# A change to a kernel

A Trainium2 kernel in Tile. Each change is traced through the code before it is run; then its result is given, and at the end why.

## The inputs

From the reference program:

~~~python
kernel_name = 'mk_decoder_preln_d2_seqx_r4_5f9f77'
~~~

The reference program's inputs, by name, type and shape:

~~~text
x: float32 [8, 112, 512]
ctx_2048: float32 [8, 375, 512]
mask_BxS2_ik0: int32 [8, 375]
mask_BxS2_bk0: bool [8, 375]
L0_attn_wq: float32 [512, 512]
L0_attn_bq: float32 [512]
L0_attn_wk: float32 [512, 512]
L0_attn_bk: float32 [512]
L0_attn_wv: float32 [512, 512]
L0_attn_bv: float32 [512]
L0_attn_wo: float32 [512, 512]
L0_attn_bo: float32 [512]
L0_xattn_Wq: float32 [512, 512]
L0_xattn_bq: float32 [512]
L0_xattn_Wk: float32 [512, 512]
L0_xattn_bk: float32 [512]
L0_xattn_Wv: float32 [512, 512]
L0_xattn_bv: float32 [512]
L0_xattn_Wo: float32 [512, 512]
L0_xattn_bo: float32 [512]
L0_xattn_ln_gamma: float32 [512]
L0_xattn_ln_beta: float32 [512]
L0_xattn_residual_scale: float32 []
L0_ffn_ln1_w: float32 [512]
L0_ffn_ln2_w: float32 [512]
L0_ffn_Wq: float32 [512, 4096]
L0_ffn_Wk: float32 [512, 512]
L0_ffn_Wv: float32 [512, 512]
L0_ffn_Wo: float32 [4096, 512]
L0_ffn_Wr: float32 [512, 32]
L0_ffn_expert_bias: float32 [32]
L0_ffn_Wg: float32 [32, 512, 256]
L0_ffn_Wu: float32 [32, 512, 256]
L0_ffn_Wd: float32 [32, 256, 512]
L0_ffn_Wsg: float32 [512, 256]
L0_ffn_Wsu: float32 [512, 256]
L0_ffn_Wsd: float32 [256, 512]
L1_attn_Wq: float32 [512, 512]
L1_attn_Wk: float32 [512, 512]
L1_attn_Wv: float32 [512, 512]
L1_attn_Wo: float32 [512, 512]
L1_attn_learnable_bias: float32 [32, 256]
L1_attn_softmax_offset: float32 [32]
L1_xattn_norm_w: float32 [512]
L1_xattn_wq: float32 [512, 512]
L1_xattn_wk: float32 [512, 512]
L1_xattn_wv: float32 [512, 512]
L1_xattn_wo: float32 [512, 512]
L1_xattn_wg: float32 [512, 512]
L1_ffn_w_gate: float32 [2048, 512]
L1_ffn_w_up: float32 [2048, 512]
L1_ffn_w_down: float32 [512, 2048]
~~~

## The kernel

This version passes the check below. Parts that the changes do not touch are left out, as marked.

~~~python
from contextlib import ExitStack, contextmanager
import numpy as np
import concourse.bass as bass
import concourse.tile as tile
from concourse import mybir
from concourse._compat import with_exitstack
from concourse.masks import make_causal_mask, make_identity
FP = mybir.dt.float32
BF = mybir.dt.bfloat16
U8 = mybir.dt.uint8
I32 = mybir.dt.int32
AF = mybir.ActivationFunctionType
ALU = mybir.AluOpType
AX = mybir.AxisListType
PSUM = bass.MemoryType.PSUM
P = 128
B, S, D = 8, 112, 512
S2 = 375
NT = B * S
NTT = NT // P
HALF = NT // 2
HB = B // 2
KC = D // P
NKC = 3
KEYS = S2 // NKC
TAIL = 96
EARLY = S2 - TAIL
NEXP, NI, TOPK = 32, 256, 8
NBLK_MIN = NT * TOPK // P
NBLK = (NT * TOPK - NEXP) // P + NEXP
NWB = 4
BLOCKS_AT_ONCE = 4
NEG = -1.0e30
STRUCK = -3.0e38
LAG = 5
@with_exitstack
def decoder(ctx: ExitStack, tc: tile.TileContext, a, out: bass.AP):
    nc = tc.nc
    V, A, G = nc.vector, nc.scalar, nc.gpsimd
    const = ctx.enter_context(tc.tile_pool(name="const", bufs=1))
    xp = ctx.enter_context(tc.tile_pool(name="xp", bufs=1))
    wp = ctx.enter_context(tc.tile_pool(name="wp", bufs=6))
    act = ctx.enter_context(tc.tile_pool(name="act", bufs=1))
    sm = ctx.enter_context(tc.tile_pool(name="sm", bufs=3))
    work = [None]
    ps = ctx.enter_context(tc.tile_pool(name="ps", bufs=2, space=PSUM))
    @contextmanager
    def phase(name):
# ... lines 49 to 62 stand in the diff
    def load_w(src, name):
        w = wp.tile([P, 4, 512], FP, tag="w", name=name)
        nc.sync.dma_start(w, src)
        return w
    def load_row(pool, src, name):
        r = pool.tile([P, src.shape[-1]], FP, tag=name, name=name)
        nc.sync.dma_start(r, src.partition_broadcast(P))
        return r
    cols = const.tile([P, 28], FP, tag="cols", name="cols")
    nc.sync.dma_start(cols, a["cols"])
    bq0, bk0, bq1, bk1, ln1w, ln2w, normw = (cols[:, 4 * i : 4 * i + 4] for i in range(7))
    shape_consts = const.tile([P, 4 * S + P + 12], FP, tag="shape_consts", name="shape_consts")
    nc.sync.dma_start(shape_consts, a["shape_consts"])
    cos0, sin0, cos1, sin1 = (shape_consts[:, i * S : (i + 1) * S] for i in range(4))
    rot1 = shape_consts[:, 4 * S : 4 * S + P]
    mask4 = shape_consts[:, 4 * S + P : 4 * S + P + 4]
    mask8 = shape_consts[:, 4 * S + P + 4 : 4 * S + P + 12]
    ident = const.tile([P, P], FP, tag="ident", name="ident")
    make_identity(nc, ident)
    causal = const.tile([S, S], FP, tag="causal", name="causal")
    make_causal_mask(nc, causal, NEG)
    eps5 = const.tile([P, 1], FP, tag="eps5", name="eps5")
    G.memset(eps5, 1e-5)
    eps6 = const.tile([P, 1], FP, tag="eps6", name="eps6")
    G.memset(eps6, 1e-6)
    causal4 = causal.unsqueeze(1).to_broadcast([S, 4, S])
    def rsqrt(dst, src, eps, scale=1.0):
        A.activation(dst, src, AF.Sqrt, bias=eps, scale=scale)
        V.reciprocal(dst, dst)
    def row_stats(mv, src):
        st = sm.tile([P, 6], FP, tag="bn", name="bn")
        V.bn_stats(st, src)
        V.bn_aggr(mv, st)
    def layernorm_scales(src):
        mv = sm.tile([P, NTT, 2], FP, tag="mv", name="mv")
        for t in range(NTT):
            row_stats(mv[:, t, :], src[t])
        rstd = sm.tile([P, NTT], FP, tag="rstd", name="rstd")
        rsqrt(rstd, mv[:, :, 1], eps5)
        return mv, rstd
    def normed(dst, src, mv, rstd, t):
        V.tensor_scalar(dst, src, mv[:, t, 0:1], rstd[:, t : t + 1], ALU.subtract, ALU.mult)
    def transpose_tile(hT, src, t, weight=None):
        tp = tp_ps()
        for c in range(KC):
            nc.tensor.transpose(tp[:, c * P : (c + 1) * P], src[:, c * P : (c + 1) * P], ident)
        dst = hT[:, :, t * P : (t + 1) * P]
        tpv = tp.rearrange("p (c q) -> p c q", c=KC)
        if weight is None:
            A.copy(dst, tpv)
        else:
            V.tensor_tensor(dst, tpv, weight.unsqueeze(2).to_broadcast([P, KC, P]), ALU.mult)
    def layernorm_T(hT):
        mv, rstd = layernorm_scales(x)
        for t in range(NTT):
            xn = work[0].tile([P, D], FP, tag="xn", name="xn")
            normed(xn, x[t], mv, rstd, t)
            transpose_tile(hT, xn, t)
    def rmsnorm_T(hT, src, weight, eps):
        ss = sm.tile([P, NTT], FP, tag="ss", name="ss")
        for t in range(NTT):
            sq = work[0].tile([P, D], FP, tag="xn", name="sq")
            A.activation(sq, src[t], AF.Square, accum_out=ss[:, t : t + 1])
        rstd = sm.tile([P, NTT], FP, tag="rstd", name="rstd")
        rsqrt(rstd, ss, eps, scale=1.0 / D)
        for t in range(NTT):
            xn = work[0].tile([P, D], FP, tag="xn", name="xn")
# ... lines 130 to 133 left out
    def matmul_k(dst, lhs, rhs, n=KC):
        for k in range(n):
            nc.tensor.matmul(dst, lhs(k), rhs(k), start=(k == 0), stop=(k == n - 1))
    def project_T(hT, w, c, half):
        pp = mm_ps()
# ... lines 139 to 144 left out
    def project_T_all(dst, hT, w, bias=None):
# ... lines 146 to 160 left out
    def value_tile(rows, nh, dh, tag, chunks=1):
        va = work[0].tile([P, chunks, nh, dh + 1], FP, tag=tag, name=tag)
        G.memset(va[:rows, :, :, dh : dh + 1], 1.0)
        return va
    def softmax_exp(s, mx):
        V.tensor_tensor(s, s, mx.unsqueeze(2).to_broadcast(list(s.shape)), ALU.subtract)
        A.activation(s, s, AF.Exp)
    def transpose_probs(s, tag):
        tp = tp_ps()
        for j in range(4):
            nc.tensor.transpose(tp[:S, j * S : (j + 1) * S], s[:, j, :], ident[:S, :S])
        pT = work[0].tile([S, 4, S], FP, tag=tag, name=tag, bufs=3)
# ... lines 173 to 176 left out
    def attention_out(oT, b, po, dh, nh, rec):
        on = work[0].tile([S, D], FP, tag="on", name="on")
# ... lines 179 to 184 left out
        tp = tp_ps()
        for c in range(KC):
            nc.tensor.transpose(tp[:, c * S : (c + 1) * S], on[:, c * P : (c + 1) * P], ident[:S, :S])
        A.copy(
            oT[:, :, b * S : (b + 1) * S], tp[:, : KC * S].rearrange("p (c q) -> p c q", c=KC)
# ... lines 190 to 192 left out
    def project_rows(hT, w, t, n=KC):
        pp = mm_ps()
        matmul_k(pp, lambda k: hT[:, k, t * P : (t + 1) * P], lambda k: w[:, k, :], n)
        return pp
    def self_values(hT, w, b, va, nh, dh, bias=None):
        pp = mm_ps()
        matmul_k(pp[:S, :], lambda k: hT[:, k, b * S : (b + 1) * S], lambda k: w[:, k, :])
        src = pp[:S, :].rearrange("p (h e) -> p h e", e=dh)
        if bias is None:
            V.tensor_copy(va[:S, 0, :, :dh], src)
        else:
            V.tensor_tensor(
                va[:S, 0, :, :dh], src, bias[:S, :].rearrange("p (h e) -> p h e", e=dh), ALU.add
            )
    def l0_self_attention():
        wq, wk_, wv, wo = (load_w(a[n], n) for n in ("a0_wq", "a0_wk", "a0_wv", "a0_wo"))
        with phase("a0") as p0:
# ... lines 210 to 213 left out
            for t in range(NTT):
                G.tensor_tensor(x[t], x[t], bo, ALU.add)
            qT = p0.tile([P, KC, NT], FP, tag="qT", name="qT")
            kT = p0.tile([P, KC, NT], FP, tag="kT", name="kT")
            oT = p0.tile([P, KC, NT], FP, tag="oT", name="oT")
            project_T_all(qT, hT, wq, bq0)
            project_T_all(kT, hT, wk_, bk0)
            for b in range(B):
                va = value_tile(S, 16, 32, "va")
                self_values(hT, wv, b, va, 16, 32, bv)
                kbd = work[0].tile([P, KC, 4, S], FP, tag="kbd", name="kbd")
                probs = []
                for c in range(KC):
                    block_diagonal(kbd[:, c], kT[:, c, b * S : (b + 1) * S], mask4, 4)
                    sc = sc_ps()
                    nc.tensor.matmul(
                        sc[:S, : 4 * S], qT[:, c, b * S : (b + 1) * S],
                        kbd[:, c].rearrange("p j q -> p (j q)"), start=True, stop=True,
                    )
                    s = work[0].tile([S, 4, S], FP, tag="s", name="s", bufs=4)
                    V.scalar_tensor_tensor(
                        s, sc[:S, : 4 * S].rearrange("p (j q) -> p j q", j=4),
                        32.0**-0.5, causal4, ALU.mult, ALU.add,
                    )
                    mx = sm.tile([S, 4], FP, tag="mx", name="mx")
                    V.tensor_reduce(mx, s, AX.X, ALU.max)
                    softmax_exp(s, mx)
                    probs.append(s)
                po = o_ps()
                for c in range(KC):
                    pT = transpose_probs(probs[c], "pT")
                    for j in range(4):
                        h = 4 * c + j
                        nc.tensor.matmul(
                            po[:S, h // 8, h % 8 * 33 : h % 8 * 33 + 33], pT[:, j, :],
                            va[:S, 0, h, :], start=True, stop=True,
                        )
                rec = sm.tile([S, 16], FP, tag="rec", name="rec")
                V.reciprocal(rec.rearrange("p (g h) -> p g h", g=2), sums_of(po, 32, 16))
                attention_out(oT, b, po, 32, 16, rec)
            for t in range(NTT):
# ... lines 255 to 261 stand in the diff
            pp = mm_ps()
            matmul_k(pp[:, :S2], lambda k: wk_[:, k, c * P : (c + 1) * P], lambda k: cT[:, k, :])
            if bias is None:
                A.copy(kT[:, c, :], pp[:, :S2])
            else:
                A.activation(kT[:, c, :], pp[:, :S2], AF.Identity, bias=bias[:, c : c + 1])
        return kT, cT
    def context_values(cT, wv, bias):
        va = value_tile(KEYS, 16, 32, "vax", NKC)
        for kc in range(NKC):
            pp = mm_ps()
            matmul_k(
                pp[:KEYS, :], lambda k: cT[:, k, kc * KEYS : (kc + 1) * KEYS], lambda k: wv[:, k, :]
            )
            src = pp[:KEYS, :].rearrange("p (h e) -> p h e", e=32)
            if bias is None:
                V.tensor_copy(va[:KEYS, kc, :, :32], src)
            else:
                V.tensor_tensor(
                    va[:KEYS, kc, :, :32], src,
                    bias[:KEYS, :].rearrange("p (h e) -> p h e", e=32), ALU.add,
                )
        return va
    def context_average(po, c, pT, va):
        for j in range(4):
            h = 4 * c + j
            for kc in range(NKC):
                nc.tensor.matmul(
                    po[:S, h // 8, h % 8 * 33 : h % 8 * 33 + 33], pT[:, kc, j, :],
                    va[:KEYS, kc, h, :], start=(kc == 0), stop=(kc == NKC - 1),
                )
    def any_early():
        with tc.tile_pool(name="early", bufs=1) as tmp:
            return counted_early(tmp)
    def counted_early(tmp):
        mi = tmp.tile([KEYS, B, NKC], I32, tag="em", name="em")
        nc.sync.dma_start(mi.rearrange("p b k -> p (b k)"), a["c0_mask"])
        mf = tmp.tile([KEYS, B, NKC], FP, tag="emf", name="emf")
        V.tensor_copy(mf, mi)
        V.tensor_scalar(mf, mf, 0.5, None, ALU.is_gt)
        G.affine_select(
            out=mf[:, :, NKC - 1], in_=mf[:, :, NKC - 1], compare_op=ALU.is_gt, fill=0.0,
            base=KEYS - TAIL, pattern=[[0, B]], channel_multiplier=-1,
        )
        rows = tmp.tile([KEYS, 1], FP, tag="emr", name="emr")
        V.tensor_reduce(rows, mf.rearrange("p b k -> p (b k)"), AX.X, ALU.add)
        one = tmp.tile([KEYS, 1], FP, tag="emo", name="emo")
        G.memset(one, 1.0)
        pp = sc_ps()
        nc.tensor.matmul(pp[:1, :1], rows, one, start=True, stop=True)
        n0 = const.tile([1, 1], I32, tag="en0", name="en0")
        V.tensor_copy(n0, pp[:1, :1])
        m1 = tmp.tile([1, B, S2], U8, tag="em1", name="em1")
        nc.sync.dma_start(m1.rearrange("p b k -> p (b k)"), a["c1_mask"])
        f1 = tmp.tile([1, B, EARLY], FP, tag="em1f", name="em1f")
        V.tensor_copy(f1, m1[:, :, :EARLY])
        r1 = tmp.tile([1, 1], FP, tag="em1r", name="em1r")
        V.tensor_reduce(r1, f1.rearrange("p b k -> p (b k)"), AX.X, ALU.add)
# ... lines 320 to 322 left out
    def tail_contexts(pool, extra=0):
        cT = pool.tile([P, B, KC, TAIL + extra], FP, tag="cTt", name="cTt")
        for b in range(B):
            nc.sync.dma_start(cT[:, b, :, :TAIL], a["ctxT"][b][:, :, EARLY:])
        return cT
    def tail_keys(kT, cT, wk_, bias):
        for half in range(2):
            bs = slice(half * HB, (half + 1) * HB)
            for c in range(KC):
                pp = mm_ps()
                matmul_k(
                    pp[:, : HB * TAIL], lambda k: wk_[:, k, c * P : (c + 1) * P],
                    lambda k: cT[:, bs, k, :TAIL],
                )
                src = pp[:, : HB * TAIL].rearrange("p (b k) -> p b k", b=HB)
                if bias is None:
                    A.copy(kT[:, c, bs, :], src)
                else:
                    A.activation(kT[:, c, bs, :], src, AF.Identity, bias=bias[:, c : c + 1])
    def tail_average(po, c, pT, va, rows):
        for j in range(4):
            h = 4 * c + j
            nc.tensor.matmul(
                po[:S, h // 8, h % 8 * 33 : h % 8 * 33 + 33], pT[:rows, j, :], va[:rows, h, :],
                start=True, stop=True,
            )
    def l0_cross_attention(early):
        wq, wk_, wv, wo = (load_w(a[n], n) for n in ("c0_wq", "c0_wk", "c0_wv", "c0_wo"))
        with phase("c0") as p0:
            bv = load_row(p0, a["c0_bv"], "bv")
            bo = load_row(p0, a["c0_bo"], "bo")
            gamma = load_row(p0, a["c0_gamma"], "gamma")
            beta = load_row(p0, a["c0_beta"], "beta")
            rs = load_row(p0, a["c0_rs"], "rs")
            V.tensor_scalar(rs, rs, 0.0, 0.3, ALU.max, ALU.min)
            V.tensor_scalar_mul(bo, bo, rs)
            def mask_terms(src, rows, n, name):
                mi = p0.tile([rows, n], I32, tag=f"{name}i", name=f"{name}i")
                with nc.allow_non_contiguous_dma(reason="one word of each key"):
                    nc.sync.dma_start(mi, src)
                mf = p0.tile([rows, n], FP, tag=f"{name}f", name=f"{name}f")
                V.tensor_copy(mf, mi)
                V.tensor_scalar(mf, mf, 0.5, None, ALU.is_gt)
                mbias = p0.tile([rows, n], FP, tag=f"{name}b", name=f"{name}b")
                V.tensor_scalar(mbias, mf, -1.0, 50.0, ALU.add, ALU.mult)
                mscale = p0.tile([rows, n], FP, tag=f"{name}s", name=f"{name}s")
                V.tensor_scalar_mul(mscale, mf, 32.0**-0.5)
                return mbias, mscale
# ... lines 371 to 383 stand in the diff
            def finish(b, po):
                den = sm.tile([S, 16], FP, tag="den", name="den")
                V.tensor_scalar_mul(
                    den.rearrange("p (g h) -> p g h", g=2), sums_of(po, 32, 16), 1.0 + 1e-8
                )
                rec = sm.tile([S, 16], FP, tag="rec", name="rec")
                V.reciprocal(rec, den)
                attention_out(oT, b, po, 32, 16, rec)
            def from_last_keys(stay):
                mbias, mscale = mask_terms(
# ... lines 394 to 423 stand in the diff
                        sc = sc_ps()
                        nc.tensor.matmul(
                            sc[:TAIL, : 4 * S], kT[:, c, b, :],
                            qbd[:, c].rearrange("p j q -> p (j q)"), start=True, stop=True,
                        )
                        pT = work[0].tile([TAIL + 1, 4, S], FP, tag="pTt", name="pTt", bufs=3)
                        e = pT[:TAIL].rearrange("p j q -> p (j q)")
                        V.tensor_scalar(e, sc[:TAIL, : 4 * S], -lim, lim, ALU.max, ALU.min)
                        A.activation(e, e, AF.Exp, bias=mbias[:, b : b + 1],
                                     scale=mscale[:, b : b + 1])
                        A.activation(pT[TAIL:].rearrange("p j q -> p (j q)"), far[TAIL:, :], AF.Exp)
                        if pending is not None:
                            tail_average(po, *pending, va, TAIL + 1)
                        pending = c, pT
                    tail_average(po, *pending, va, TAIL + 1)
                    finish(b, po)
            def from_all_keys():
# ... lines 441 to 447 stand in the diff
                    for c in range(KC):
                        pT = work[0].tile([KEYS, NKC, 4, S], FP, tag="pTx", name="pTx")
                        for kc in range(NKC):
                            i = b * NKC + kc
                            sc = sc_ps()
                            nc.tensor.matmul(
                                sc[:KEYS, : 4 * S], kT[:, c, kc * KEYS : (kc + 1) * KEYS],
                                qbd[:, c].rearrange("p j q -> p (j q)"), start=True, stop=True,
                            )
                            e = pT[:, kc].rearrange("p j q -> p (j q)")
                            V.tensor_scalar(e, sc[:KEYS, : 4 * S], -lim, lim, ALU.max, ALU.min)
                            A.activation(e, e, AF.Exp, bias=mbias[:, i : i + 1],
                                         scale=mscale[:, i : i + 1])
                        if pending is not None:
                            context_average(po, *pending, va)
                        pending = c, pT
                    context_average(po, *pending, va)
                    finish(b, po)
            by_early(early, "c0", from_last_keys, from_all_keys)
            mv = sm.tile([P, NTT, 2], FP, tag="mv", name="mv")
            delta = [p0.tile([P, D], FP, tag=f"d{t}", name=f"d{t}") for t in range(NTT)]
            for t in range(NTT):
                pp = project_rows(oT, wo, t)
                V.scalar_tensor_tensor(delta[t], pp, rs, bo, ALU.mult, ALU.add)
                row_stats(mv[:, t, :], delta[t])
            rstd = sm.tile([P, NTT], FP, tag="rstd", name="rstd")
            rsqrt(rstd, mv[:, :, 1], eps5)
            for t in range(NTT):
                normed(delta[t], delta[t], mv, rstd, t)
                G.tensor_tensor(delta[t], delta[t], gamma, ALU.mult)
                V.tensor_tensor(x[t], x[t], delta[t], ALU.add)
    def by_early(early, name, last_keys, all_keys):
        n = nc.values_load(early[0:1, 0:1], min_val=0, max_val=B * S2)
        outer = work[0]
        with tc.If(n < 1) as no_early:
            with tc.tile_pool(name=f"{name}s", bufs=1) as stay, tc.tile_pool(name=f"{name}t", bufs=2) as w:
                work[0] = w
                last_keys(stay)
        with no_early.Else():
            with tc.tile_pool(name=f"{name}a", bufs=2) as w:
                work[0] = w
                all_keys()
        work[0] = outer
    def l0_block():
        with tc.tile_pool(name="y", bufs=1) as yp:
            y = [yp.tile([P, D], FP, tag=f"y{t}", name=f"y{t}") for t in range(NTT)]
# ... lines 494 to 500 left out
    def rope_halves(dst, pp):
        src = pp.rearrange("p (b q) -> p b q", q=S)
        qc = work[0].tile([P, HB, S], FP, tag="qc", name="qc")
        V.tensor_tensor(qc, src, cos0.unsqueeze(1).to_broadcast([P, HB, S]), ALU.mult)
        qs = work[0].tile([P, HB, S], FP, tag="qs", name="qs")
        for lo, hi in ((0, 64), (64, 0)):
            V.tensor_tensor(
                qs[lo : lo + 64], src[hi : hi + 64],
                sin0[lo : lo + 64].unsqueeze(1).to_broadcast([64, HB, S]), ALU.mult,
            )
        G.tensor_tensor(dst.rearrange("p (b q) -> p b q", q=S), qc, qs, ALU.add)
    def l0_block_attention(y):
        wk_, wv = load_w(a["f0_wk"], "f0_wk"), load_w(a["f0_wv"], "f0_wv")
        with phase("f0") as p0:
            hT = new_hT()
            rmsnorm_T(hT, y, ln1w, eps5)
            kT = p0.tile([P, 4, NT], FP, tag="kT", name="kT")
            v = p0.tile([S, B, D], FP, tag="v", name="v")
            def new_queries(hg):
                qT = p0.tile([P, 4, NT], FP, tag="qT", name="qT", bufs=2)
# ... lines 521 to 527 left out
            qT, wq = new_queries(0)
# ... lines 529 to 534 left out
            def probabilities(hg, qT, b):
                sc = sc_ps()
                tok = slice(b * S, (b + 1) * S)
                for j in range(4):
                    nc.tensor.matmul(
                        sc[:S, j * S : (j + 1) * S], qT[:, j, tok], kT[:, hg // 2, tok],
                        start=True, stop=True,
                    )
                s = work[0].tile([S, 4, S], FP, tag="s", name="s", bufs=4)
                V.scalar_tensor_tensor(
                    s, sc[:S, : 4 * S].rearrange("p (j q) -> p j q", j=4),
                    128.0**-0.5, causal4, ALU.mult, ALU.add,
                )
                mx = sm.tile([S, 4], FP, tag="mx", name="mx")
                V.tensor_reduce(mx, s, AX.X, ALU.max)
                softmax_exp(s, mx)
                den = sm.tile([S, 4], FP, tag="den", name="den")
                V.tensor_reduce(den, s, AX.X, ALU.add)
                rec = sm.tile([S, 4], FP, tag="rec", name="rec")
                V.reciprocal(rec, den)
                G.tensor_tensor(s, s, rec.unsqueeze(2).to_broadcast([S, 4, S]), ALU.mult)
                return s
            outs = o_ps()
            def average(hg, oT, b, s):
                pT = transpose_probs(s, "pT")
                po = outs[:, b % 2, :]
                kv = hg // 2
                nc.tensor.matmul(
                    po[:, : 4 * S], v[:, b, kv * P : (kv + 1) * P],
                    pT.rearrange("p j q -> p (j q)"), start=True, stop=True,
                )
                A.copy(
                    oT[:, :, b * S : (b + 1) * S], po[:, : 4 * S].rearrange("p (j q) -> p j q", j=4)
                )
            def project_out(oT, wo, t):
                V.tensor_tensor(y[t], y[t], project_rows(oT, wo, t), ALU.add)
            waiting, finished = [], []
            for hg in range(8):
                wo = load_w(a["f0_wo"][hg], "f0_wo")
                oT = p0.tile([P, 4, NT], FP, tag="oT", name="oT", bufs=2)
                if hg < 7:
                    qT_next, wq = new_queries(hg + 1)
                for b in range(B):
                    waiting.append((hg, oT, b, probabilities(hg, qT, b)))
                    if hg < 7:
                        project_queries(qT_next, wq, b)
                    if len(waiting) > 2:
                        average(*waiting.pop(0))
# ... lines 583 to 586 left out
                qT = qT_next
            for one in waiting:
# ... lines 589 to 603 left out
    def l0_block_experts(y):
        with phase("e0") as p0:
# ... lines 606 to 629 left out
            before = p0.tile([P, P], BF, tag="before", name="before")
# ... lines 631 to 661 left out
            den = p0.tile([P, NTT], FP, tag="wden", name="wden")
# ... lines 663 to 666 left out
            earlier = p0.tile([P, NTT + 1, NEXP], BF, tag="earlier", name="earlier")
# ... lines 668 to 680 left out
            more = sm.tile([NEXP, NTT], FP, tag="more", name="more")
# ... lines 682 to 705 left out
            same = p0.tile([P, NBLK - NWB], FP, tag="same", name="same")
# ... lines 707 to 749 left out
            tok = p0.tile([P, NBLK], FP, tag="tok", name="tok")
# ... lines 751 to 769 left out
            rows = [p0.tile([P, D + NEXP], FP, tag=f"hrow{i}", name=f"hrow{i}") for i in range(NWB)]
# ... lines 771 to 781 left out
            def hidden(i):
                h = rows[i % NWB]
                wgu, wd = wbuf[i % NWB]
                tp = tp_ps()
# ... lines 786 to 804 left out
            def back(i, hid, w):
                wd = wbuf[i % NWB][1]
                tp = sc_ps()
# ... lines 808 to 844 left out
    def gated(dst, wg, wu, hT):
        for half in range(2):
            tok = slice(half * HALF, (half + 1) * HALF)
# ... lines 848 to 853 left out
    def l1_self_attention():
        wq, wk_, wv, wo = (load_w(a[n], n) for n in ("a1_wq", "a1_wk", "a1_wv", "a1_wo"))
        with phase("a1") as p0:
            rows = p0.tile([S, 32, S], FP, tag="rows", name="rows")
# ... lines 858 to 881 left out
            qT = p0.tile([P, KC, NT], FP, tag="qT", name="qT")
            kT = p0.tile([P, KC, NT], FP, tag="kT", name="kT")
            oT = p0.tile([P, KC, NT], FP, tag="oT", name="oT")
            def rope16(dst, pp):
# ... lines 886 to 890 left out
                V.tensor_tensor(
                    qs, pr[:, :HALF].rearrange("p (b q) -> p b q", q=S),
                    sin1.unsqueeze(1).to_broadcast([P, HB, S]), ALU.mult,
                )
                qc = work[0].tile([P, HB, S], FP, tag="qc", name="qc")
                G.tensor_tensor(
                    qc, raw.rearrange("p (b q) -> p b q", q=S),
                    cos1.unsqueeze(1).to_broadcast([P, HB, S]), ALU.mult,
                )
                V.tensor_tensor(dst.rearrange("p (b q) -> p b q", q=S), qc, qs, ALU.add)
            for dst, w in ((qT, wq), (kT, wk_)):
                for half in range(2):
                    for c in range(KC):
                        rope16(dst[:, c, half * HALF : (half + 1) * HALF], project_T(hT, w, c, half))
            for b in range(B):
                tok = slice(b * S, (b + 1) * S)
                va = value_tile(S, 32, 16, "va")
                self_values(hT, wv, b, va, 32, 16)
                mxs = sm.tile([S, 32], FP, tag="mxs", name="mxs")
                po = o_ps()
                def probabilities(c, g, kbd):
                    h0 = 8 * c + 4 * g
                    sc = sc_ps()
                    nc.tensor.matmul(
                        sc[:S, : 4 * S], qT[:, c, tok],
                        kbd[:, 4 * g : 4 * g + 4, :].rearrange("p j q -> p (j q)"),
                        start=True, stop=True,
                    )
                    s = work[0].tile([S, 4, S], FP, tag="s", name="s", bufs=4)
                    V.scalar_tensor_tensor(
                        s, sc[:S, : 4 * S].rearrange("p (j q) -> p j q", j=4),
                        16.0**-0.5, dist[:, h0 : h0 + 4, :], ALU.mult, ALU.add,
                    )
                    mx = mxs[:, h0 : h0 + 4]
                    V.tensor_reduce(mx, s, AX.X, ALU.max)
                    V.tensor_tensor(mx, mx, off[:, h0 : h0 + 4], ALU.max)
                    softmax_exp(s, mx)
                    return h0, s
                def average(h0, s):
                    pT = transpose_probs(s, "pT")
                    for j in range(4):
                        h = h0 + j
                        nc.tensor.matmul(
                            po[:S, h // 16, h % 16 * 17 : h % 16 * 17 + 17], pT[:, j, :],
                            va[:S, 0, h, :], start=True, stop=True,
                        )
                waiting = []
                for c in range(KC):
                    kbd = work[0].tile([P, 8, S], FP, tag="kbd", name="kbd8")
                    block_diagonal(kbd, kT[:, c, tok], mask8, 8)
                    for g in range(2):
                        waiting.append(probabilities(c, g, kbd))
                        if len(waiting) > 2:
                            average(*waiting.pop(0))
                for one in waiting:
                    average(*one)
                den = sm.tile([S, 32], FP, tag="den", name="den")
                V.tensor_tensor(den, off, mxs, ALU.subtract)
                A.activation(den, den, AF.Exp)
                rec = sm.tile([S, 32], FP, tag="rec", name="rec")
                dv = den.rearrange("p (g h) -> p g h", g=2)
                V.tensor_tensor(dv, dv, sums_of(po, 16, 32), ALU.add)
                V.reciprocal(rec, den)
                attention_out(oT, b, po, 16, 32, rec)
            for t in range(NTT):
                V.tensor_tensor(x[t], x[t], project_rows(oT, wo, t), ALU.add)
    def l1_cross_attention(early):
# ... lines 958 to 963 stand in the diff
            )
            hT = new_hT()
            mv, rstd = layernorm_scales(x)
            for t in range(NTT):
                normed(xn[t], x[t], mv, rstd, t)
            rmsnorm_T(hT, xn, normw, eps6)
            gate = xn
            for t in range(NTT):
                A.activation(gate[t], project_rows(hT, wg, t), AF.Sigmoid)
            qT = p0.tile([P, KC, NT], FP, tag="qT", name="qT")
# ... lines 974 to 980 stand in the diff
                V.tensor_scalar(mbias, mbias, -1.0, -NEG, ALU.add, ALU.mult)
                return mbias, some
            def finish(b, po, some):
                rec = sm.tile([S, 16], FP, tag="rec", name="rec")
                V.reciprocal(rec.rearrange("p (g h) -> p g h", g=2), sums_of(po, 32, 16))
# ... lines 986 to 1040 stand in the diff
                    kT, cT = context_keys(b, wk_, None)
                    va = context_values(cT, wv, None)
                    mbias, some = mask_of(b, 0, "mbias")
                    po = o_ps()
                    def probabilities(c):
                        s = work[0].tile([S, 4, S2], FP, tag="sx", name="sx")
                        for j in range(4):
                            rows = slice(32 * j, 32 * j + 32)
                            sc = sc_ps()
                            nc.tensor.matmul(
                                sc[:S, :S2], qT[rows, c, tok], kT[rows, c, :], start=True, stop=True
                            )
                            V.scalar_tensor_tensor(
                                s[:, j, :], sc[:S, :S2], 32.0**-0.5, mbias, ALU.mult, ALU.add
                            )
                        mx = sm.tile([S, 4], FP, tag="mx", name="mx")
                        V.tensor_reduce(mx, s, AX.X, ALU.max)
                        softmax_exp(s, mx)
                        return c, s
                    def average(c, s):
                        pT = work[0].tile([KEYS, NKC, 4, S], FP, tag="pTx", name="pTx")
                        for kc in range(NKC):
                            tp = tp_ps()
                            for j in range(4):
                                nc.tensor.transpose(
                                    tp[:KEYS, j * S : (j + 1) * S],
                                    s[:, j, kc * KEYS : (kc + 1) * KEYS], ident[:S, :S],
                                )
                            A.copy(pT[:, kc], tp[:KEYS, : 4 * S].rearrange("p (j q) -> p j q", j=4))
                        context_average(po, c, pT, va)
                    pending = None
                    for c in range(KC):
                        now = probabilities(c)
                        if pending is not None:
                            average(*pending)
                        pending = now
                    average(*pending)
                    finish(b, po, some)
            by_early(early, "c1", from_last_keys, from_all_keys)
            for t in range(NTT):
                V.tensor_tensor(gate[t], gate[t], project_rows(oT, wo, t), ALU.mult)
                G.tensor_tensor(x[t], x[t], gate[t], ALU.add)
    def l1_feed_forward():
        with phase("f1") as p0:
# ... lines 1085 to 1087 left out
            for i in range(4):
                wg, wu = load_w(a["f1_wg"][i], "f1_wg"), load_w(a["f1_wu"][i], "f1_wu")
                for c in range(4):
                    cs = slice(c * P, (c + 1) * P)
                    gated(h[:, 4 * i + c, :], wg[:, :, cs], wu[:, :, cs], hT)
            wd = [load_w(a["f1_wd"][i], "f1_wd") for i in range(4)]
            for t in range(NTT):
                po = tp_ps()
# ... lines 1096 to 1192 left out
~~~

## The check

Each version is built for the chip and then run in the instruction-level simulator with its race detector on. The run must end, and the outputs must be finite and agree with the reference within bounds. A version can fail by a data race, a semaphore race, a deadlock, NaN or inf, wrong values, a read of memory that it has not written, or a refusal by the build. The simulator fills memory that was never written with NaN and refuses most reads of bytes that still belong to an earlier tile. Tile gives a tile its slot at its first write; tiles of one tag take their slots in the order in which the code first writes them, while other ready work may be reordered; a deadlock over slots is found when the kernel is built.

## Change 1, to the kernel above

~~~diff
--- before.py
+++ after.py
@@ -49,14 +49,31 @@
         with tc.tile_pool(name=name, bufs=1) as stay, tc.tile_pool(name=f"{name}w", bufs=2) as w:
             work[0] = w
             yield stay
+    pair = [ps.tile([P, 2, 512], FP, tag=f"pair{i}", name=f"pair{i}", bufs=1) for i in range(4)]
+    turns = {"mm": 0, "sc": 0, "tp": 0}
+    def turn(what):
+        turns[what] += 1
+        return turns[what] % 2
     def mm_ps():
-        return ps.tile([P, 512], FP, tag="mm", name="mm")
+        return pair[0][:, turn("mm"), :]
     def sc_ps():
-        return ps.tile([P, 512], FP, tag="sc", name="sc")
+        return pair[1][:, turn("sc"), :]
     def tp_ps():
-        return ps.tile([P, 512], FP, tag="tp", name="tp")
+        return pair[2][:, turn("tp"), :]
     def o_ps():
-        return ps.tile([P, 2, 512], FP, tag="o", name="o", bufs=1)
+        return pair[3]
+    def one_mm_ps():
+        return pair[0][:, 0, :]
+    def sums_ps():
+        return pair[0][:, 1, :]
+    four = [pair[1][:, 0, :], pair[1][:, 1, :], pair[3][:, 0, :], pair[3][:, 1, :]]
+    def four_heads(lhs, rhs, m, n):
+        for c in range(KC):
+            for j in range(4):
+                rows = slice(32 * j, 32 * j + 32)
+                nc.tensor.matmul(four[j][:m, c * n : (c + 1) * n], lhs(c)[rows], rhs(c)[rows],
+                                 start=True, stop=True)
+        return [bank[:m, : KC * n].rearrange("p (c k) -> p c k", c=KC) for bank in four]
     x = [xp.tile([P, D], FP, tag=f"x{t}", name=f"x{t}") for t in range(NTT)]
     for t in range(NTT):
         nc.sync.dma_start(x[t], a["x"][t * P : (t + 1) * P, :])
@@ -255,7 +272,7 @@
                 pp = project_rows(oT, wo, t)
                 V.tensor_tensor(x[t], x[t], pp, ALU.add)
     def context_keys(b, wk_, bias):
-        cT = work[0].tile([P, KC, S2], FP, tag="cT", name="cT")
+        cT = work[0].tile([P, KC, S2], FP, tag="cT", name="cT", bufs=1)
         nc.sync.dma_start(cT, a["ctxT"][b])
         kT = work[0].tile([P, KC, S2], FP, tag="kTx", name="kTx")
         for c in range(KC):
@@ -371,13 +388,19 @@
             lim = 50.0 * 32.0**0.5
             hT = new_hT()
             layernorm_T(hT)
+            cTt = tail_contexts(p0, 1)
+            for b in range(B):
+                ce = work[0].tile([P, KC, EARLY], FP, tag="cTe", name="cTe", bufs=1)
+                nc.sync.dma_start(ce, a["ctxT"][b][:, :, :EARLY])
+                V.tensor_reduce(cTt[:, b, :, TAIL : TAIL + 1].rearrange("p c o -> p (c o)"), ce,
+                                AX.X, ALU.add)
             for t in range(NTT):
                 G.tensor_tensor(x[t], x[t], beta, ALU.add)
             qT = p0.tile([P, KC, NT], FP, tag="qT", name="qT")
             oT = p0.tile([P, KC, NT], FP, tag="oT", name="oT")
             project_T_all(qT, hT, wq, bq1)
-            def queries_by_head(b):
-                qbd = work[0].tile([P, KC, 4, S], FP, tag="kbd", name="qbd")
+            def queries_by_head(b, bufs):
+                qbd = work[0].tile([P, KC, 4, S], FP, tag="kbd", name="qbd", bufs=bufs)
                 for c in range(KC):
                     block_diagonal(qbd[:, c], qT[:, c, b * S : (b + 1) * S], mask4, 4)
                 return qbd
@@ -394,30 +417,24 @@
                     a["c0_mask"].rearrange("p (b k) -> p b k", k=NKC)[KEYS - TAIL :, :, NKC - 1],
                     TAIL, B, "mt",
                 )
-                cT = tail_contexts(stay, 1)
-                for b in range(B):
-                    ce = work[0].tile([P, KC, EARLY], FP, tag="cTe", name="cTe")
-                    nc.sync.dma_start(ce, a["ctxT"][b][:, :, :EARLY])
-                    V.tensor_reduce(cT[:, b, :, TAIL : TAIL + 1].rearrange("p c o -> p (c o)"), ce,
-                                    AX.X, ALU.add)
                 bvs = stay.tile([TAIL + 1, D], FP, tag="bvs", name="bvs")
                 V.tensor_copy(bvs, bv[: TAIL + 1, :])
                 V.tensor_scalar_mul(bvs[TAIL:, :], bvs[TAIL:, :], float(EARLY))
                 far = stay.tile([TAIL + 1, 4 * S], FP, tag="far", name="far")
                 G.memset(far[TAIL:, :], -50.0)
                 kT = stay.tile([P, KC, B, TAIL], FP, tag="kTt", name="kTt")
-                tail_keys(kT, cT, wk_, bk1)
+                tail_keys(kT, cTt, wk_, bk1)
                 for b in range(B):
                     va = work[0].tile([TAIL + 1, 16, 33], FP, tag="vat", name="vat")
                     G.memset(va[:TAIL, :, 32:33], 1.0)
                     G.memset(va[TAIL:, :, 32:33], float(EARLY))
                     pp = mm_ps()
-                    matmul_k(pp[: TAIL + 1, :], lambda k: cT[:, b, k, :], lambda k: wv[:, k, :])
+                    matmul_k(pp[: TAIL + 1, :], lambda k: cTt[:, b, k, :], lambda k: wv[:, k, :])
                     V.tensor_tensor(
                         va[:, :, :32], pp[: TAIL + 1, :].rearrange("p (h e) -> p h e", e=32),
                         bvs.rearrange("p (h e) -> p h e", e=32), ALU.add,
                     )
-                    qbd = queries_by_head(b)
+                    qbd = queries_by_head(b, 2)
                     po = o_ps()
                     pending = None
                     for c in range(KC):
@@ -441,7 +458,7 @@
                 mbias, mscale = mask_terms(a["c0_mask"], KEYS, B * NKC, "ma")
                 for b in range(B):
                     kT, cT = context_keys(b, wk_, bk1)
-                    qbd = queries_by_head(b)
+                    qbd = queries_by_head(b, 1)
                     va = context_values(cT, wv, bv)
                     po = o_ps()
                     pending = None
@@ -958,6 +975,7 @@
         wg, wq, wk_, wv, wo = (load_w(a[n], n) for n in ("c1_wg", "c1_wq", "c1_wk", "c1_wv", "c1_wo"))
         with phase("c1") as p0:
             xn = [p0.tile([P, D], FP, tag=f"g{t}", name=f"xn{t}") for t in range(NTT)]
+            cTt = tail_contexts(p0)
             mask = p0.tile([S, B, S2], U8, tag="mask", name="mask")
             nc.sync.dma_start(
                 mask.rearrange("p b k -> p (b k)"), a["c1_mask"].partition_broadcast(S)
@@ -974,7 +992,7 @@
             oT = p0.tile([P, KC, NT], FP, tag="oT", name="oT")
             project_T_all(qT, hT, wq)
             def mask_of(b, lo, tag):
-                mbias = work[0].tile([S, S2 - lo], FP, tag=tag, name=tag)
+                mbias = work[0].tile([S, S2 - lo], FP, tag=tag, name=tag, bufs=2 if lo else 1)
                 V.tensor_copy(mbias, mask[:, b, lo:])
                 some = sm.tile([S, 1], FP, tag="some", name="some")
                 V.tensor_reduce(some, mbias, AX.X, ALU.max)
@@ -986,55 +1004,63 @@
                 V.tensor_scalar_mul(rec, rec, some)
                 attention_out(oT, b, po, 32, 16, rec)
             def from_last_keys(stay):
-                cT = tail_contexts(stay)
                 kT = stay.tile([P, KC, B, TAIL], FP, tag="kTt", name="kTt")
-                tail_keys(kT, cT, wk_, None)
-                for b in range(B):
-                    tok = slice(b * S, (b + 1) * S)
-                    va = work[0].tile([TAIL, 16, 33], FP, tag="vat", name="vat")
-                    G.memset(va[:, :, 32:33], 1.0)
-                    pp = mm_ps()
-                    matmul_k(pp[:TAIL, :], lambda k: cT[:, b, k, :], lambda k: wv[:, k, :])
-                    A.copy(va[:, :, :32], pp[:TAIL, :].rearrange("p (h e) -> p h e", e=32))
+                tail_keys(kT, cTt, wk_, None)
+                pv = sums_ps()
+                def probabilities(b):
                     mbias, some = mask_of(b, EARLY, "mbt")
-                    po = o_ps()
-                    def probabilities(c):
-                        kbd = work[0].tile([P, 4, TAIL], FP, tag="kbt", name="kbt")
-                        G.tensor_tensor(
-                            kbd, kT[:, c, b, :].unsqueeze(1).to_broadcast([P, 4, TAIL]),
-                            mask4.unsqueeze(2).to_broadcast([P, 4, TAIL]), ALU.mult,
+                    scores = four_heads(lambda c: qT[:, c, b * S : (b + 1) * S],
+                                        lambda c: kT[:, c, b, :], S, TAIL)
+                    probs = []
+                    for sc in scores:
+                        s = work[0].tile([S, KC, TAIL], FP, tag="st", name="st", bufs=9)
+                        V.scalar_tensor_tensor(
+                            s, sc, 32.0**-0.5, mbias.unsqueeze(1).to_broadcast([S, KC, TAIL]),
+                            ALU.mult, ALU.add,
                         )
-                        sc = sc_ps()
-                        nc.tensor.matmul(
-                            sc[:S, : 4 * TAIL], qT[:, c, tok], kbd.rearrange("p j k -> p (j k)"),
-                            start=True, stop=True,
-                        )
-                        s = work[0].tile([S, 4, TAIL], FP, tag="st", name="st", bufs=4)
-                        V.scalar_tensor_tensor(
-                            s, sc[:S, : 4 * TAIL].rearrange("p (j k) -> p j k", j=4), 32.0**-0.5,
-                            mbias.unsqueeze(1).to_broadcast([S, 4, TAIL]), ALU.mult, ALU.add,
-                        )
+                        probs.append(s)
+                    for s in probs:
                         mx = sm.tile([S, 4], FP, tag="mx", name="mx")
                         V.tensor_reduce(mx, s, AX.X, ALU.max)
                         softmax_exp(s, mx)
-                        return c, s
-                    def average(c, s):
+                        den = sm.tile([S, 4], FP, tag="den4", name="den4")
+                        V.tensor_reduce(den, s, AX.X, ALU.add)
+                        rec = sm.tile([S, 4], FP, tag="rec4", name="rec4")
+                        V.reciprocal(rec, den)
+                        V.tensor_scalar_mul(rec, rec, some)
+                        G.tensor_tensor(s, s, rec.unsqueeze(2).to_broadcast([S, 4, TAIL]), ALU.mult)
+                    return probs
+                def average(b, va, probs):
+                    pTs = []
+                    for s in probs:
                         tp = tp_ps()
+                        for c in range(KC):
+                            nc.tensor.transpose(
+                                tp[:TAIL, c * S : (c + 1) * S], s[:, c, :], ident[:S, :S]
+                            )
+                        pT = work[0].tile([TAIL, KC, S], FP, tag="pTt", name="pTt", bufs=6)
+                        A.copy(pT, tp[:TAIL, : 4 * S].rearrange("p (c q) -> p c q", c=KC))
+                        pTs.append(pT)
+                    for c in range(KC):
                         for j in range(4):
-                            nc.tensor.transpose(
-                                tp[:TAIL, j * S : (j + 1) * S], s[:, j, :], ident[:S, :S]
+                            h = 4 * c + j
+                            nc.tensor.matmul(
+                                pv[32 * j : 32 * j + 32, c * S : (c + 1) * S],
+                                va[:, 32 * h : 32 * h + 32], pTs[j][:, c, :], start=True, stop=True,
                             )
-                        pT = work[0].tile([TAIL, 4, S], FP, tag="pTt", name="pTt", bufs=3)
-                        A.copy(pT, tp[:TAIL, : 4 * S].rearrange("p (j q) -> p j q", j=4))
-                        tail_average(po, c, pT, va, TAIL)
-                    waiting = []
-                    for c in range(KC):
-                        waiting.append(probabilities(c))
-                        if len(waiting) > 2:
-                            average(*waiting.pop(0))
-                    for one in waiting:
-                        average(*one)
-                    finish(b, po, some)
+                    A.copy(oT[:, :, b * S : (b + 1) * S],
+                           pv[:, : KC * S].rearrange("p (c q) -> p c q", c=KC))
+                waiting = None
+                for b in range(B):
+                    probs = probabilities(b)
+                    if waiting is not None:
+                        average(*waiting)
+                    va = work[0].tile([TAIL, D], FP, tag="vat", name="vat")
+                    pp = one_mm_ps()
+                    matmul_k(pp[:TAIL, :], lambda k: cTt[:, b, k, :], lambda k: wv[:, k, :])
+                    A.copy(va, pp[:TAIL, :])
+                    waiting = b, va, probs
+                average(*waiting)
             def from_all_keys():
                 for b in range(B):
                     tok = slice(b * S, (b + 1) * S)
~~~

### Trace

1. Hunks in order.
 - PSUM helpers: the tags mm, sc, tp (2 slots each) and o become four permanent `[P, 2, 512]` tiles pair0..pair3, `bufs=1`. `turn` picks halves. New names: `one_mm_ps`, `sums_ps`, `four`, `four_heads`.
 - `context_keys`: tag cT to `bufs=1`.
 - c0 phase: `cTt = tail_contexts(p0, 1)` and the `ce` sums move ahead of the If, with tag cTe `bufs=1`. `queries_by_head` takes `bufs`.
 - c0 last keys: `cT` becomes `cTt`, with `queries_by_head(b, 2)`. All keys: `queries_by_head(b, 1)`.
 - c1: `cTt` is loaded early, and mbias gets `bufs=2 if lo else 1`.
 - c1 last keys: rewritten with row-tiled scores, normalised probabilities, column-tiled sums in `pv`, and a copy straight to `oT`.

2. PSUM space. One pair tile is 2 x 512 x 4 = 4096 B, two banks. Four of them are 8 banks, 16 KiB, exactly full. The old total was 2+2+2+2 = 8. No printed line makes any other PSUM tile, so it fits.

3. Does the rotation hand out a bank still in use? `turn("mm")` gives 1, 0, 1, 0. Printed users finish a bank before the second following call: `project_rows` returns pp and the next instruction reads it; `transpose_probs` fills tp and copies; `tail_keys` writes and copies. Now both halves belong to one tile, so reuse is an ordinary WAR dependency on the same bank, which Tile tracks. A long-lived mm tile beside two short ones would collide in value. The printed lines have none; the bodies of `gated`, `hidden` and `back` are left out.

4. `o_ps` returns the same pair3 for every b. The first `po` matmul of b+1 follows in code the reads of b in `finish`, so WAR orders it. In f0, `outs[:, b % 2, :]` still names two different banks.

5. c0 move. The `ce` loop runs with `work[0]` equal to the phase pool. Trip b=0: the DMA writes `[P,4,279]`, then the reduction writes `cTt[:, 0, :, 96:97]`. Trip 1's DMA waits for the release of the single slot. Trip 7 is alike. Column 96 is written for all b, and columns 0..95 by `tail_contexts`. Readers `tail_keys` (`:TAIL`) and the va matmul (97 columns) therefore find every byte written, under the name `cTt`.

6. Single slots: can they deadlock? cT of b is last read by `context_values(cT, ...)`, in code before cT of b+1 is written. qbd of b is last read by the score matmul at c=3; the pending `context_average` reads only pT and va. mbias of b is last read at c=3 of the same b. No old tile is needed after a new first write. Tag kbd gets 2 in the last-keys pool and 1 in the all-keys pool, which are separate pools.

7. SBUF space for the c0 all-keys branch, in bytes, with 32 B rounding.
 - const about 3584; x 14336; weights 6 x 8192 = 49152; hT 14336 if it is the only act tile; sm about 704 x 3 = 2112. Sum 83520.
 - p0: four rows and rs 8224, qT and oT 28672, delta 14336, masks 512, cTt 12416. Sum 64160.
 - Phase work pool: xn 4096, ce 4480. Sum 8576.
 - Branch: cT 6016, kTx 2 x 6016 = 12032, kbd 7168, vax 12672, pTx 10752, on 4096. Sum 52736.
 - Total 208992 against about 208 KiB = 212992. The margin is near 4 KB, and some sm, const and act lines are left out. The printed tiles fit; the sum cannot be closed exactly. The last-keys branch loses one ce slot and is smaller than it was.

8. The same for c1 all keys: 83520 + p0 (14336 + 12288 + 3008 + 28672 = 58304) + 4096 + branch (6016 + 12032 + 12672 + 1504 + 12032 + 10752 + 4096 = 59104) = 205024. It fits with room.

9. `four_heads`. For c=0, j=0..3: lhs is `qT[32j:32j+32, 0, tok]` as [32,112] and rhs is `kT[rows, 0, b, :]` as [32,96], into `four[j][:112, 0:96]`. At c=3 the columns are 288..383, below 512. Could different row tiles write one bank? That collides according to the Trainium skill's PSUM page. Here bank j receives only row tile j: pair1 halves for j=0,1 and pair3 halves for j=2,3. The next b reuses bank j from the same row tile, and after the VectorE read. Earlier full-array writers of those banks were read before this branch. The question closes on `four[j]`.

10. `start=True` on every score matmul clears bits over the bank's quadrants, not data. Each product is a single matmul, so nothing accumulates across the clear.

11. Probabilities. s for j holds `[S, c, k]` for head 4c+j. The max, exp and sum run along k; rec is `[S,4]` by c and is multiplied by `some`, the factor formerly in `finish`. The GpSimd multiply touches SBUF only. Tag st: 4 per b with the previous 4 held, 8 live of 9 slots. The sm tags mx, den4 and rec4 are used at once, 3 slots each.

12. Average. Transposes take `s[:, c, :]` [112,96] to `tp[:96, c*112 : ...]`, 448 columns. pTt has 4 live of 6. The sum matmul has lhsT `va[:, 32h:32h+32]` [96,32] and rhs [96,112], out `pv[32j:32j+32, c*112:...]`. Row 32j+e of chunk c is channel 128c+32j+e = 32h+e, which is the layout that `attention_out` produced. Columns end at 448.

13. Do four column tiles in one bank collide? All contract over the same partitions 0..95, so there is one row tile. Different column tiles may access disjoint partitions of one bank together, and starts 0/32/64/96 are legal. The clear is per quadrant and no sum is open.

14. `pv` is pair0 half 1, and `one_mm_ps` is half 0. Inside the loop `mm_ps` is never called, so half 1 is not taken. `tail_keys` used both halves earlier, and its ScalarE copies precede by WAR. pv of b+1 waits for the `A.copy` into `oT`.

15. Loop order: b=0 makes probs 0 and va 0. b=1 makes probs 1, average 0, va 1. At b=7 average 6 runs, then the final `average(*waiting)` does 7. All eight `oT` slices are written. vat holds one live of two slots. `va` is `[TAIL, D]`, fully written, and the ones column is no longer needed because den comes from s.

16. Weighing. No certain fault appears. The riskiest new access is the row-tiled writes of `four_heads`, closed by one bank per j in `four`. What remains is the narrow c0 space and the unseen users of rotating banks in e0 and f1. The forecast is that the version should pass, with a space refusal as the main alternative.

Verdict before the run: it passes the check (chance of passing: 80 in 100).

### Result

The version passed the check.

## Why change 1 passed

A near version failed with a data race:

~~~text
PsumBankConflict: PSUM bank conflict (core 0): PE WRITE(pair3_76) and the earlier PE WRITE(pair3_76) both use PSUM bank 6, partitions 0-31, and nothing orders them: the earlier instruction is PE instruction #3890 and engine PE is only synchronized with PE instructions through #3885. PSUM collision: two Tensor Engine matmuls from different row tiles (stationary operands at SBUF partitions 0 and 64, tiling mode 32x128) write the same PSUM bank quadrant (partitions 0-111 and 0-111) without ordering. The PE array runs different row tiles of one tiling mode concurrently; on trn2 this is NRT error 1004 (PSUM_COLLISION) at 4 or more fp32 columns per matmul and silently wrong sums at 1-2 columns.
[cut]
~~~

From that version to this one (the hunks that bear on the fault; 2 others are left out):

~~~diff
--- before.py
+++ after.py
@@ -68,14 +67,12 @@
     def sums_ps():
         return pair[0][:, 1, :]
-    def four_ps():
-        return pair[1 + 2 * turn("four")]
-    def four_heads(dst, lhs, rhs, n):
-        for j in range(4):
-            rows = slice(32 * j, 32 * j + 32)
-            nc.tensor.matmul(
-                dst[: lhs.shape[-1], j % 2, j // 2 * n : (j // 2 + 1) * n], lhs[rows], rhs[rows],
-                start=True, stop=True,
-            )
-        return dst[: lhs.shape[-1], :, : 2 * n]
+    four = [pair[1][:, 0, :], pair[1][:, 1, :], pair[3][:, 0, :], pair[3][:, 1, :]]
+    def four_heads(lhs, rhs, m, n):
+        for c in range(KC):
+            for j in range(4):
+                rows = slice(32 * j, 32 * j + 32)
+                nc.tensor.matmul(four[j][:m, c * n : (c + 1) * n], lhs(c)[rows], rhs(c)[rows],
+                                 start=True, stop=True)
+        return [bank[:m, : KC * n].rearrange("p (c k) -> p c k", c=KC) for bank in four]
     x = [xp.tile([P, D], FP, tag=f"x{t}", name=f"x{t}") for t in range(NTT)]
     for t in range(NTT):
@@ -1011,58 +1008,58 @@
                 tail_keys(kT, cTt, wk_, None)
                 pv = sums_ps()
-                def probabilities(b, c, va, mbias, some):
-                    sc = four_heads(four_ps(), qT[:, c, b * S : (b + 1) * S], kT[:, c, b, :], TAIL)
-                    s = work[0].tile([S, 4, TAIL], FP, tag="st", name="st", bufs=5)
-                    V.scalar_tensor_tensor(
-                        s.rearrange("p (i g) k -> p i (g k)", i=2), sc, 32.0**-0.5,
-                        mbias.unsqueeze(1).to_broadcast([S, 2, 2 * TAIL]), ALU.mult, ALU.add,
-                    )
-                    mx = sm.tile([S, 4], FP, tag="mx", name="mx")
-                    V.tensor_reduce(mx, s, AX.X, ALU.max)
-                    softmax_exp(s, mx)
-                    den = sm.tile([S, 4], FP, tag="den4", name="den4")
-                    V.tensor_reduce(den, s, AX.X, ALU.add)
-                    rec = sm.tile([S, 4], FP, tag="rec4", name="rec4")
-                    V.reciprocal(rec, den)
-                    V.tensor_scalar_mul(rec, rec, some)
-                    G.tensor_tensor(s, s, rec.unsqueeze(2).to_broadcast([S, 4, TAIL]), ALU.mult)
-                    return b, c, va, s
-                def average(b, c, va, s):
-                    tp = tp_ps()
-                    for j in range(4):
-                        nc.tensor.transpose(
-                            tp[:TAIL, j * S : (j + 1) * S], s[:, j, :], ident[:S, :S]
+                def probabilities(b):
+                    mbias, some = mask_of(b, EARLY, "mbt")
+                    scores = four_heads(lambda c: qT[:, c, b * S : (b + 1) * S],
+                                        lambda c: kT[:, c, b, :], S, TAIL)
+                    probs = []
+                    for sc in scores:
+                        s = work[0].tile([S, KC, TAIL], FP, tag="st", name="st", bufs=9)
+                        V.scalar_tensor_tensor(
+                            s, sc, 32.0**-0.5, mbias.unsqueeze(1).to_broadcast([S, KC, TAIL]),
+                            ALU.mult, ALU.add,
                         )
-                    pT = work[0].tile([TAIL, 4, S], FP, tag="pTt", name="pTt", bufs=3)
-                    A.copy(pT, tp[:TAIL, : 4 * S].rearrange("p (j q) -> p j q", j=4))
-                    for i, j in enumerate(HEADS):
-                        h = 4 * c + j
-                        nc.tensor.matmul(
-                            pv[32 * j : 32 * j + 32, c * S : (c + 1) * S],
-                            va[:, 32 * h : 32 * h + 32], pT[:, i, :], start=True, stop=True,
-                        )
-                    if c % 2:
-                        A.copy(
-                            oT[:, c - 1 : c + 1, b * S : (b + 1) * S],
-                            pv[:, (c - 1) * S : (c + 1) * S].rearrange("p (c q) -> p c q", c=2),
-                        )
-                waiting = []
+                        probs.append(s)
+                    for s in probs:
+                        mx = sm.tile([S, 4], FP, tag="mx", name="mx")
+                        V.tensor_reduce(mx, s, AX.X, ALU.max)
+                        softmax_exp(s, mx)
+                        den = sm.tile([S, 4], FP, tag="den4", name="den4")
+                        V.tensor_reduce(den, s, AX.X, ALU.add)
+                        rec = sm.tile([S, 4], FP, tag="rec4", name="rec4")
+                        V.reciprocal(rec, den)
+                        V.tensor_scalar_mul(rec, rec, some)
+                        G.tensor_tensor(s, s, rec.unsqueeze(2).to_broadcast([S, 4, TAIL]), ALU.mult)
+                    return probs
+                def average(b, va, probs):
+                    pTs = []
+                    for s in probs:
+                        tp = tp_ps()
+                        for c in range(KC):
+                            nc.tensor.transpose(
+                                tp[:TAIL, c * S : (c + 1) * S], s[:, c, :], ident[:S, :S]
+                            )
+                        pT = work[0].tile([TAIL, KC, S], FP, tag="pTt", name="pTt", bufs=6)
+                        A.copy(pT, tp[:TAIL, : 4 * S].rearrange("p (c q) -> p c q", c=KC))
+                        pTs.append(pT)
+                    for c in range(KC):
+                        for j in range(4):
+                            h = 4 * c + j
+                            nc.tensor.matmul(
+                                pv[32 * j : 32 * j + 32, c * S : (c + 1) * S],
+                                va[:, 32 * h : 32 * h + 32], pTs[j][:, c, :], start=True, stop=True,
+                            )
+                    A.copy(oT[:, :, b * S : (b + 1) * S],
+                           pv[:, : KC * S].rearrange("p (c q) -> p c q", c=KC))
+                waiting = None
                 for b in range(B):
-                    va = work[0].tile([TAIL, D], FP, tag="vat", name="vat", bufs=3)
+                    probs = probabilities(b)
+                    if waiting is not None:
+                        average(*waiting)
+                    va = work[0].tile([TAIL, D], FP, tag="vat", name="vat")
                     pp = one_mm_ps()
                     matmul_k(pp[:TAIL, :], lambda k: cTt[:, b, k, :], lambda k: wv[:, k, :])
                     A.copy(va, pp[:TAIL, :])
-                    mbt, some = mask_of(b, EARLY, "mbt")
-                    mbias = work[0].tile([S, 2 * TAIL], FP, tag="mbt2", name="mbt2")
-                    V.tensor_copy(
-                        mbias.rearrange("p (g k) -> p g k", g=2),
-                        mbt.unsqueeze(1).to_broadcast([S, 2, TAIL]),
-                    )
-                    for c in range(KC):
-                        waiting.append(probabilities(b, c, va, mbias, some))
-                        if len(waiting) > 3:
-                            average(*waiting.pop(0))
-                for one in waiting:
-                    average(*one)
+                    waiting = b, va, probs
+                average(*waiting)
             def from_all_keys():
                 for b in range(B):
~~~

The likeliest break was the new set of 32-row score matmuls. `lhs(c)[rows]` with `rows = slice(32 * j, 32 * j + 32)` puts each j in its own row tile, and no wait orders the sixteen matmuls of one b behind one another. The PSUM skill page and the message state the deciding rule: two row tiles of one tiling mode may not write one bank quadrant unordered. Here the line `four = [pair[1][:, 0, :], pair[1][:, 1, :], pair[3][:, 0, :], pair[3][:, 1, :]]`, used as `four[j]`, gives each row tile its own bank. The four c values in a bank all come from the same row tile, and a VectorE read stands between one b and the next.

The near version wrote `dst[: lhs.shape[-1], j % 2, ...]`. There j=0 and j=2 shared half 0, and j=1 and j=3 shared half 1. Distinct columns through `j // 2 * n` do not separate accesses to one bank. Its message names `pair3_76`, bank 6, and stationary partitions 0 and 64. Those are j=0 and j=2 in the first half of pair3. PE instruction #3890 is the earlier write, and PE was synchronized only through #3885.

In the sums, `pv[32 * j : 32 * j + 32, ...]` shares a bank safely: these are column tiles of one row tile, in disjoint quadrants.

On a chip. No chip run of this version is shown, and a pass in the simulator leaves that open.

The trace in hindsight. The forecast was right. Step 9 decided it: it asked whether different row tiles write one bank and closed that on `four[j]`, the line whose counterpart failed in the near version. Step 13 separated the column-tiled `pv` writes from that hazard. The recount gives the same totals, 208992 bytes for c0 all keys and 205024 for c1 all keys, and 8 of 9 `st` slots live.

Step 7 could not close the c0 space sum, whose printed margin is about 3,800 bytes, and step 3 left the users of rotating banks in `gated`, `hidden` and `back` open. Both rested on left-out lines; the pass settles them for the build and the simulator. Step 12 compared with the layout of `attention_out`, part of which is left out.

To carry over. When a change slices matmul operands at 32-partition starts so that they become row tiles, list for each PSUM bank which row tiles write it with no wait between them; separate columns do not help, while column tiles of one row tile on disjoint partitions may share a bank.
